# A change to a kernel

A Trainium2 kernel in raw Bass. Each change is traced through the code before it is run; then its result is given, and at the end why.

## The inputs

From the reference program:

~~~python
kernel_name = 'mk_decoder_preln_d1_seqx_r4_b651c7'
~~~

The reference program's inputs, by name, type and shape:

~~~text
x: float32 [8, 256, 256]
ctx_1024: float32 [8, 256, 256]
L0_attn_Wq: float32 [256, 256]
L0_attn_bq: float32 [256]
L0_attn_Wk: float32 [256, 256]
L0_attn_bk: float32 [256]
L0_attn_Wv: float32 [256, 256]
L0_attn_bv: float32 [256]
L0_attn_Wo: float32 [256, 256]
L0_attn_bo: float32 [256]
L0_xattn_wq_w: float32 [256, 256]
L0_xattn_wq_b: float32 [256]
L0_xattn_wk_w: float32 [256, 256]
L0_xattn_wk_b: float32 [256]
L0_xattn_wv_w: float32 [256, 256]
L0_xattn_wv_b: float32 [256]
L0_xattn_wc_w: float32 [256, 256]
L0_xattn_wc_b: float32 [256]
L0_ffn_Wr: float32 [256, 8]
L0_ffn_br: float32 [8]
L0_ffn_W1: float32 [8, 256, 1024]
L0_ffn_b1: float32 [8, 1024]
L0_ffn_W2: float32 [8, 1024, 256]
L0_ffn_b2: float32 [8, 256]
~~~

## The kernel

This version passes the check below. Parts that the changes do not touch are left out, as marked.

~~~python
from contextlib import ExitStack
import numpy as np
import concourse.bass as bass
from concourse import mybir
F32 = mybir.dt.float32
F16 = mybir.dt.float16
I32 = mybir.dt.int32
U32 = mybir.dt.uint32
ALU = mybir.AluOpType
ACT = mybir.ActivationFunctionType
AX = mybir.AxisListType
P = 128
BATCH, SEQ, D = 8, 256, 256
H, DH = 16, 16
KD = D // P
T = SEQ // P
NT = BATCH * T
PAIRS = H // 2
QUADS = H // 4
STACK = 64
E, TOP, DFF = 8, 2, 1024
KF = DFF // P
WSCALE = 256.0
GSCALE = 4096.0
TOKENS = BATCH * SEQ
NB = (TOKENS * TOP) // P + E - 1
ROWS = TOKENS + P
EPS = 1e-5
SCALE = float(DH) ** -0.5
THETA = 10000.0
ROW_MAX = 32
U_XNT, U_QK, U_V, S1_USES = 0, (1, 2), (3, 4), 5
# ... lines 33 to 38 stand in the diff
    angles = np.arange(SEQ, dtype=np.float32)[:, None] * freqs[None, :]
    cos, sin = np.cos(angles), np.sin(angles)
    return (np.concatenate([cos, cos], 1).astype(np.float32),
            np.concatenate([-sin, sin], 1).astype(np.float32))
def head_cumsum_matrix():
    f = np.arange(D)
    same = (f[:, None] % DH) == (f[None, :] % DH)
    return (same & (f[:, None] // DH <= f[None, :] // DH)).astype(np.float32)
def routing_constants():
    e, p = np.arange(E), np.arange(P)[:, None]
    before = np.concatenate([e[None, :] < e[:, None], e[None, :] <= e[:, None]])
    columns = {
        "experts": e, "positions": np.arange(P), "blocks": np.arange(NB + 1), "block_floors": P * np.arange(TOKENS // P),
        "before": before.reshape(-1),
        "tokens": P * np.arange(NT)[None, :] + p - TOKENS,
        "spare_row": p,
    }
    return {k: np.broadcast_to(v, (P, v.shape[-1])).astype(np.float32) for k, v in columns.items()}
def routing_columns():
    widths = {k: v.shape[1] for k, v in routing_constants().items()}
    starts = np.cumsum([0, *widths.values()]).tolist()
    return starts[-1], {k: (at, n) for (k, n), at in zip(widths.items(), starts)}
def rank_matrices():
    p = np.arange(P)
    return np.concatenate([p[:, None] < p[None, :], np.ones((P, P), bool)], 1).astype(np.float16)
def build(nc, x, ctxT, w_qkv, b_qkv, w_o, b_o, wx_q, wx_k, wx_v, wx_c, bx_q, bx_k, bx_v, bx_c,
          wr, br, w1, b1, w2, b2, cos, sin, cumsum_m, ident, rank_m, route_c, spare_x, spare_rows, rows, out):
    with ExitStack() as ctx:
        scope = ctx
        def sb(name, shape, dt=F32):
            return scope.enter_context(nc.sbuf_tensor(name, shape, dt))
        def sem(name):
            return ctx.enter_context(nc.semaphore(name))
        X = sb("X", [P, NT * D])
        wxq_sb = sb("wxq_sb", [P, KD, D])
        wxkv_sb = sb("wxkv_sb", [P, 2, KD, D])
        wxc_sb = sb("wxc_sb", [P, KD, D])
        bxq_sb = sb("bxq_sb", [P, KD])
        bxk_sb = sb("bxk_sb", [P, KD])
        bxv_sb = sb("bxv_sb", [P, KD])
        bxc_sb = sb("bxc_sb", [P, D])
        cum_sb = sb("cum_sb", [P, KD, D])
        wr_sb = sb("wr_sb", [P, KD, E])
        br_sb = sb("br_sb", [P, E])
        b1_sb = sb("b1_sb", [P, E * KF])
# ... lines 84 to 95 stand in the diff
        staged = [sb(f"staged{i}", [P, DFF]) for i in range(2)]
        XC = 4 * P
        NC = TOKENS // XC
        TC = XC // P
        PIECES = [*((c * TC, TC) for c in range(NC - 1)), *((NT - n * T, T) for n in (2, 1))]
        NP = len(PIECES)
        below = ctx.enter_context(ExitStack())
        scope = below
        kv = sb("kv", [P, NC, KD, XC])
        weights_in = [*staged, *(kv[:, c].rearrange("p k s -> p (k s)") for c in range(2))]
        attention = ctx.enter_context(ExitStack())
        scope = attention
        xn = sb("xn", [P, T, D])
        xnT = sb("xnT", [P, KD, SEQ])
        qk = sb("qk", [P, T, 2 * D])
        rot_c = sb("rot_c", [P, T, 2 * D])
        rot_s = sb("rot_s", [P, T, 2 * D])
        roped = rot_c
        wqkv_sb = sb("wqkv_sb", [P, KD, 3 * D])
        bqkv_sb = sb("bqkv_sb", [P, 3 * D])
        v_raw = sb("v_raw", [P, T, D])
        k_stack = sb("k_stack", [P, T, H, STACK], F16)
        cos_sb = sb("cos_sb", [P, T, DH])
        sin_sb = sb("sin_sb", [P, T, DH])
        q_stack = [sb(f"q_stack{i}", [P, T, H, STACK], F16) for i in range(2)]
        qT = sb("qT", [P, PAIRS, SEQ], F16)
        mx = sb("mx", [P, T, H])
        wo_sb = sb("wo_sb", [P, QUADS, D])
        bo_sb = sb("bo_sb", [P, D])
        qmT = sb("qmT", [P, PAIRS, SEQ], F16)
        kT = [sb(f"kT{i}", [P, H, SEQ], F16) for i in range(2)]
        v1 = [sb(f"v1{i}", [P, T, H, 2 * DH]) for i in range(2)]
        probs = [sb(f"probs{i}", [P, 4, SEQ]) for i in range(2)]
        o_rows = sb("o_rows", [P, 2 * SEQ // 32, 32])
        rsums = sb("rsums", [P, 2 * SEQ // 32])
        oT = sb("oT", [P, QUADS, SEQ])
        attention.close()
        early = W1[:, E // 2:, :, :, :].rearrange("p e k h n -> p (e k h n)").bitcast(F32).rearrange(
            "p (b k s) -> p b k s", k=KD, s=XC)
        ctx_sb = [early[:, c] for c in range(NC)]
        k_exp = [early[:, NC + i] for i in range(2)]
        k_relu = [early[:, NC + 2 + i] for i in range(2)]
        x3T = wxkv_sb[:, :, :, :].rearrange("p w k n -> p (w k n)").rearrange("p (k s) -> p k s", s=XC)
        cross = ctx.enter_context(ExitStack())
        scope = cross
        xn2 = sb("xn2", [P, TC, D])
        xT = sb("xT", [P, KD, XC])
# ... lines 143 to 285 left out
        ranks_done = sem("ranks_done")
        routed = sem("routed")
        gates_split = sem("gates_split")
        table_ready = sem("table_ready")
        high_gates = sem("high_gates")
        pos_ready = sem("pos_ready")
        table_done = sem("table_done")
        experts_ready = sem("experts_ready")
        ids_ready = sem("ids_ready")
        ids_copied = sem("ids_copied")
        xg_transposed = sem("xg_transposed")
        xgT_moved = sem("xgT_moved")
        first_done = sem("first_done")
        gelu_done = sem("gelu_done")
        hi_split = sem("hi_split")
        lo_split = sem("lo_split")
        second_done = sem("second_done")
        gated_b2_ready = sem("gated_b2_ready")
        y_ready = sem("y_ready")
        added = sem("added")
        w1_copied = sem("w1_copied")
        gathered = [sem(f"gathered{i}") for i in range(2)]
        w_loaded = [sem(f"w_loaded{i}") for i in range(4)]
        w_scaled = sem("w_scaled")
        w_high = sem("w_high")
        w_low = sem("w_low")
        second_low_dve = sem("second_low_dve")
        X_ORDER = [("xT", 0, 0, 0), ("xT", 0, 1, 0), ("q", 0, 0, 0), ("q", 0, 1, 0), ("xT", 1, 0, 0), ("xT", 1, 1, 0),
                   ("q", 1, 0, 0), ("q", 1, 1, 0),
                   ("xT", 2, 0, 1), ("xT", 2, 1, 2), ("wc", 0, 0, 0), ("wc", 0, 1, 1), ("q", 2, 0, 2), ("q", 2, 1, 0),
                   ("wc", 1, 0, 1), ("wc", 1, 1, 2), ("x3T", 0, 0, 0), ("x3T", 0, 1, 1), ("xT", 3, 0, 3), ("xT", 3, 1, 4),
                   ("logits", 0, 0, 2), ("q", 3, 0, 0), ("q", 3, 1, 1), ("wc", 2, 0, 5), ("wc", 2, 1, 6),
                   ("xT", 4, 0, 3), ("xT", 4, 1, 4), ("q", 4, 0, 2), ("q", 4, 1, 0), ("x3T", 1, 0, 1), ("x3T", 1, 1, 5),
                   ("wc", 3, 0, 6), ("logits", 1, 0, 3), ("wc", 4, 0, 4), ("x3T", 2, 0, 2), ("x3T", 2, 1, 0),
                   ("logits", 2, 0, 1), ("x3T", 3, 0, 5), ("x3T", 3, 1, 6), ("logits", 3, 0, 2),
                   ("x3T", 4, 0, 3), ("x3T", 4, 1, 4), ("logits", 4, 0, 0)]
        def x_use(what, c, part=0):
            n = [u[:3] for u in X_ORDER].index((what, c, part))
            bank = X_ORDER[n][3]
            return n, bank, sum(u[3] == bank for u in X_ORDER[:n])
        def x_arrived(eng, what, c, part=0):
            n, bank, _ = x_use(what, c, part)
            eng.wait_ge(x_done, n + 1)
            return x_ps[bank], x_moved[bank]
        def x_left(eng, what, c, part=0):
            _, bank, before = x_use(what, c, part)
            eng.wait_ge(x_moved[bank], before + 1)
# ... lines 333 to 339 stand in the diff
        def beside(c):
            n = PIECES[c][1]
            return slice(n, 2 * n) if c == NP - 1 else slice(0, n)
        def tokens_beside(c):
            return slice(beside(c).start * P, beside(c).stop * P)
        SHARERS = NP - 2
        def mixing_rows(c):
            return xn2[:, beside(c), :]
        def normalised(which, c):
            return mixing_rows(c) if which == 2 or c == NC - 2 else xn3[:, beside(c), :]
        def row_parts(c):
            return q_relu[:, :, :].rearrange("p k s -> p (k s)").bitcast(F16).rearrange(
                "p (t d) -> p t d", t=TC) if c == NC - 2 else xs[:, beside(c), :]
        def chunk_rows(c):
            first, n = PIECES[c]
            return X[:, first * D:(first + n) * D].rearrange("p (t d) -> p t d", d=D)
        def dram_rows(array, c):
            first, n = PIECES[c]
            return array[first * P:(first + n) * P, :].rearrange("(t p) d -> p t d", p=P)
        def mixture(c, m):
            first, n = PIECES[c]
            return kv[:, first // TC, m, first % TC * P:(first % TC + n) * P]
        def halves(c):
            return range(PIECES[c][1] // 2)
        def s2_slot(b, u):
            return u % 2, S2_USES // 2 * b + u // 2
        def at(eng, count):
            return count if isinstance(count, int) else eng.to_reg(count)
        def seq_rows(b):
            return X[:, bass.ds(b % BATCH * (T * D), T * D)].rearrange("p (t d) -> p t d", t=T)
        def nothing(n):
            pass
        def iterations(eng, step, keys=(nothing, nothing), mixing=(nothing, nothing)):
            step(-2, 0, (True, False, False), keys[0])
            step(-1, 1, (True, True, False), keys[1])
            with eng.Fori(0, (BATCH - 2) // 2) as two:
                step(2 * two, 0, (True, True, True), nothing)
                step(2 * two + 1, 1, (True, True, True), nothing)
            step(BATCH - 2, 0, (False, True, True), mixing[0])
            step(BATCH - 1, 1, (False, False, True), mixing[1])
        def expert_pair(eng, two):
            pair = eng.value_load(expert_pairs[0:1, bass.ds(two, 1)], min_val=0, max_val=E * E - 1)
            return pair % E, pair // E
        def blocks_in_turn(eng, step, experts_of=None):
            def pair(two):
                return (None, None) if experts_of is None else expert_pair(eng, two + experts_of // 2)
            def steps(two):
                e = pair(two)
                step(two, 0, 3, e[0])
                step(two, 1, 3, e[1])
            steps(0)
            with eng.Fori(1, (NB - 3) // 2) as two:
                steps(two)
            last = (NB - 3) // 2
            e = pair(last)
            step(last, 0, 2, e[0])
            step(last, 1, 1, e[1])
            e = pair(last + 1) if experts_of == 0 else e
            step(last + 1, 0, 0, e[0])
        def second_place(u):
            return u % len(weights_in)
        def second_loads(u):
            return u // len(weights_in) + 1 + (E if second_place(u) < KD else 0)
        DVE_HALVES = (1, 3, 5, 7, 12, 13)
        def pool_halves(u):
            return u - sum(d < u for d in DVE_HALVES)
        def second_split(eng, u):
            if u in DVE_HALVES:
                eng.wait_ge(second_low_dve, DVE_HALVES.index(u) + 1)
            else:
                eng.wait_ge(w_low, 2 * E + pool_halves(u) + 1)
        def second_half(weights, u):
            return weights[:, u // 2, (u % 2) * KF // 2:(u % 2 + 1) * KF // 2]
        def loaded_half(u):
            return weights_in[second_place(u)][:, :].rearrange("p (k n) -> p k n", n=D)
        LN0, XN0 = BATCH + 1, T * (BATCH + 1)
        block = ctx.enter_context(nc.Block())
        @block.sync
        def _(sp):
            xv = x.rearrange("(t p) d -> p t d", p=P)
            Xv = X[:, :].rearrange("p (t d) -> p t d", d=D)
            sp.dma_start(Xv[:, 0:T, :], xv[:, 0:T, :]).then_inc(x0_loaded, 16)
            sp.dma_start(id_sb[:, :], ident).then_inc(x0_loaded, 16)
            sp.dma_start(wqkv_sb[:, :, :], w_qkv.rearrange("(k p) n -> p k n", p=P)).then_inc(wqkv_loaded, 16)
            sp.dma_start(bqkv_sb[:, :], b_qkv.partition_broadcast(P)).then_inc(wqkv_loaded, 16)
            sp.dma_start(cos_sb[:, :, :], cos.rearrange("(t p) n -> p t n", p=P)).then_inc(wqkv_loaded, 16)
            sp.dma_start(sin_sb[:, :, :], sin.rearrange("(t p) n -> p t n", p=P)).then_inc(wqkv_loaded, 16)
            def load_context(c):
                sp.dma_start(ctx_sb[c], ctxT[:, c * XC:(c + 1) * XC].rearrange("(k p) n -> p k n", p=P)
                             ).then_inc(ctx_loaded[c], 16)
            for dst, src in ((wxkv_sb[:, 0], wx_k), (cum_sb[:, :, :], cumsum_m), (wxkv_sb[:, 1], wx_v)):
                sp.dma_start(dst, src.rearrange("(k p) n -> p k n", p=P)).then_inc(keys_loaded, 16)
            for dst, src in ((bxk_sb, bx_k), (bxv_sb, bx_v)):
                sp.dma_start(dst[:, :], src.rearrange("(k p) -> p k", p=P),
                             allow_slow_non_contiguous=True).then_inc(keys_loaded, 16)
            load_context(0)
            load_context(1)
            sp.dma_start(Xv[:, T:NT, :], xv[:, T:, :]).then_inc(x_loaded, 16)
            sp.dma_start(bo_sb[:, :], b_o.partition_broadcast(P)).then_inc(wo_loaded, 16)
            for k in range(KD):
                sp.dma_start(staged[k][:, :], w1[0, k * P:(k + 1) * P, :]).then_inc(w_loaded[k], 16)
            for c in range(2, NC):
                load_context(c)
            sp.dma_start(wo_sb[:, :, :], w_o.rearrange("(k p) n -> p k n", p=P)).then_inc(wo_loaded, 16)
            for dst, src in ((wxq_sb, wx_q), (wxc_sb, wx_c), (wr_sb, wr)):
                sp.dma_start(dst[:, :, :], src.rearrange("(k p) n -> p k n", p=P)).then_inc(cross_loaded, 16)
            for dst, src in ((bxq_sb, bx_q), (b1_sb, b1)):
                sp.dma_start(dst[:, :], src.rearrange("(k p) -> p k", p=P),
                             allow_slow_non_contiguous=True).then_inc(cross_loaded, 16)
            for dst, src in ((bxc_sb, bx_c), (br_sb, br)):
                sp.dma_start(dst[:, :], src.partition_broadcast(P)).then_inc(cross_loaded, 16)
            sp.dma_start(out[TOKENS:, :], spare_x).then_inc(spare_stored, 16)
            sp.dma_start(rows[TOKENS:, :], spare_rows).then_inc(spare_stored, 16)
# ... lines 453 to 457 left out
            def second_layer(u):
                place = second_place(u)
                if u >= len(weights_in):
                    second_split(sp, u - len(weights_in))
                elif place < KD:
                    sp.wait_ge(w_low, 2 * E - KD + place + 1)
                else:
                    for half in range(2):
                        n, _, _ = x_use("wc", place - KD, half)
                        sp.wait_ge(x_done, n + 1)
                sp.dma_start(loaded_half(u), second_half(w2.rearrange("e (k p) n -> p e k n", p=P), u)).then_inc(w_loaded[place], 16)
# ... lines 469 to 478 left out
            second_layer(0)
            second_layer(1)
            store_x(0)
            second_layer(2)
            second_layer(4)
            second_layer(5)
            second_layer(3)
            store_x(1)
            store_rows(0)
            second_layer(6)
# ... lines 489 to 493 left out
            second_layer(7)
# ... lines 495 to 498 left out
            for u in range(8, 2 * E):
                second_layer(u)
# ... lines 501 to 510 left out
        def _(pool):
            nc.gpsimd.memset(minus_half[:, :], -0.5).then_inc(half_set, 1)
            pool.wait_ge(half_set, 1)
            def inverse_deviation(n, stats_done, of):
# ... lines 515 to 518 left out
                nc.gpsimd.tensor_scalar(var_eps[:, c], mv[:, of, 1], EPS, None, ALU.add).then_inc(var_ready, 1)
# ... lines 520 to 529 left out
                nc.gpsimd.tensor_tensor(rstd[:, of], guess[:, c], newton[:, 2, c], ALU.mult).then_inc(ln_rstd, 1)
# ... lines 531 to 569 left out
            def shift(b, o, t):
                last_two = [s2_slot(b, U_SC[g]) for g in (PAIRS * t + PAIRS - 2, PAIRS * t + PAIRS - 1)]
                moved = [at(pool, n + 1) for _, n in last_two]
                pool.wait_ge(half_set, 1)
                for (bank, _), n in zip(last_two, moved):
# ... lines 575 to 582 left out
            def chunk_deviation(which, c):
                n, before, of = ln_use(which, c)
                inverse_deviation(LN0 + n, XN0 + before + PIECES[c][1], of)
            def add_cross_bias(c):
                pool.wait_ge(cross_loaded, CROSS_LOADS)
                pool.wait_ge(xc_normed, tiles_to(c))
                nc.gpsimd.tensor_tensor(chunk_rows(c), chunk_rows(c), bxc_sb[:, :].unsqueeze(1).to_broadcast([P, PIECES[c][1], D]),
# ... lines 590 to 595 left out
            def second_low(u):
                pool.wait_ge(w_high, 2 * E + u + 1)
                nc.gpsimd.tensor_tensor(second_half(W2[:, :, :, 1, :], u), loaded_half(u), second_half(W2[:, :, :, 0, :], u),
                                        ALU.subtract).then_inc(w_low, 1)
            def low_rows(c):
                pool.wait_ge(x3_high, c + 1)
                rows_of = row_parts(c)
                nc.gpsimd.tensor_tensor(rows_of[:, :, D:], normalised(3, c), rows_of[:, :, 0:D], ALU.subtract).then_inc(x3_low, 1)
# ... lines 604 to 621 left out
                if stages[1]:
                    shift(j + 1, 1 - o, 1)
                if stages[0]:
                    inverse_deviation(j + 3, T * (j + 3) + T, slice(0, T))
                also(3)
            def first_keys(n):
                if n == 2:
                    ratios(0)
                if n == 3:
                    ratios(1)
            def last_keys(n):
                if n == 2:
                    ratios(2)
                if n == 3:
                    ratios(3)
            def first_mixing(n):
                if n == 0:
                    chunk_deviation(2, 0)
                    chunk_deviation(2, 1)
                if n == 1:
                    add_cross_bias(0)
                if n == 2:
                    mix(0)
                if n == 3:
                    chunk_deviation(2, 2)
                    add_cross_bias(1)
            def last_mixing(n):
                if n == 0:
                    mix(1)
                    chunk_deviation(2, 3)
                if n == 1:
                    add_cross_bias(2)
                    second_low(0)
                    chunk_deviation(3, 0)
                if n == 2:
                    add_cross_bias(3)
                    mix(2)
                    chunk_deviation(3, 1)
                    second_low(2)
            for stack in (*q_stack, k_stack):
                nc.gpsimd.memset(stack[:, :, :, ROW_MAX:ROW_MAX + DH], 0.0).then_inc(stacks_cleared, 1)
            pool.wait_ge(stacks_cleared, 3)
            nc.gpsimd.memset(k_stack[:, :, :, ROW_MAX:ROW_MAX + 1], 1.0).then_inc(consts_set, 1)
            for i in range(2):
                nc.gpsimd.memset(v1[i][:, :, :, DH:], 1.0).then_inc(consts_set, 1)
            pool.wait_ge(consts_set, 3)
# ... lines 668 to 682 stand in the diff
            second_low(4)
            second_low(6)
            for u in (*range(8, 12), 14, 15):
                second_low(u)
            pool.wait_ge(rows_stored, 16 * NP)
            pool.wait_ge(x_stored, 16 * NP)
            pool.wait_ge(spare_stored, 32)
            pool.wait_ge(experts_ready, 2)
            pool.wait_ge(ids_ready, 1)
            def gather(i, o, copies):
                if not isinstance(i, int) or i >= 2:
                    pool.wait_ge(half_set, 1)
                    pool.wait_ge(xg_transposed, at(pool, i - 1))
                nc.gpsimd.tensor_copy(gather_ids[o][:, :], block_rows[:, bass.ds(i, 1)]).then_inc(ids_copied, 1)
                copied = at(pool, copies + 1)
                pool.wait_ge(half_set, 1)
                pool.wait_ge(ids_copied, copied)
                nc.gpsimd.indirect_dma_start(xg[o][:, :], None, rows, bass.IndirectOffsetOnAxis(ap=gather_ids[o][:, :], axis=0)
                                             ).then_inc(gathered[o], 16)
            def gate_b2(i, o):
                e = pool.value_load(block_expert[0:1, bass.ds(i, 1)], min_val=0, max_val=E - 1)
                if not isinstance(i, int) or i >= 2:
                    pool.wait_ge(half_set, 1)
                    pool.wait_ge(y_ready, at(pool, i - 1))
                nc.gpsimd.tensor_tensor(gated_b2[o][:, :].unsqueeze(1), b2_sb[:, bass.ds(e, 1), :],
                                        block_gates[:, bass.ds(i, 1)].unsqueeze(2).to_broadcast([P, 1, D]),
                                        ALU.mult).then_inc(gated_b2_ready, 1)
            def add(i, o, copies):
                nc.gpsimd.tensor_copy(add_ids[o][:, :], block_rows[:, bass.ds(i, 1)]).then_inc(ids_copied, 1)
                copied, have, before = at(pool, copies + 1), at(pool, i + 1), at(pool, 16 * i)
                pool.wait_ge(half_set, 1)
                pool.wait_ge(ids_copied, copied)
                pool.wait_ge(y_ready, have)
                pool.wait_ge(added, before)
                nc.gpsimd.indirect_dma_start(out, bass.IndirectOffsetOnAxis(ap=add_ids[o][:, :], axis=0), y[o][:, :], None,
                                             compute_op=ALU.add).then_inc(added, 16)
            def block_step(two, o, ahead, e):
                i = 2 * two + o
                if ahead >= 3:
                    gather(i + 3, 1 - o, 3 + 2 * i)
                if ahead >= 1:
                    gate_b2(i + 1, 1 - o)
                add(i, o, 2 * i + 4 if ahead >= 3 else i + NB)
            for i in range(3):
                gather(i, i % 2, i)
            pool.wait_ge(b2_loaded, 16)
            pool.wait_ge(ids_ready, 3)
            gate_b2(0, 0)
            blocks_in_turn(pool, block_step)
        @block.scalar
        def _(act):
            act.wait_ge(x0_loaded, 32)
            nc.scalar.copy(id16[:, :], id_sb[:, :]).then_inc(id16_ready, 1)
# ... lines 736 to 749 left out
            def move_even_kT(b, o, r):
                bank, _ = s2_slot(b, U_KT[r])
# ... lines 752 to 755 left out
            def move_qmT(b, o, t):
                bank, _ = s2_slot(b, U_RT[t])
# ... lines 758 to 773 left out
            def second_layer(u):
                place = second_place(u)
                high = second_half(W2[:, :, :, 0, :], u)
                act.wait_ge(w_loaded[place], 16 * second_loads(u))
                if u in DVE_HALVES:
                    nc.scalar.activation(high, loaded_half(u), ACT.Copy, scale=WSCALE).then_inc(w_high, 1)
                else:
                    nc.scalar.activation(loaded_half(u), loaded_half(u), ACT.Copy, scale=WSCALE).then_inc(w_scaled, 1)
                    act.wait_ge(w_scaled, 2 * E + pool_halves(u) + 1)
                    nc.scalar.copy(high, loaded_half(u)).then_inc(w_high, 1)
# ... lines 784 to 792 left out
            def move_xT(c):
                for k in range(KD):
# ... lines 795 to 797 left out
                    nc.scalar.copy(xT[:, k, tokens_beside(c)], src[:, 0:PIECES[c][1] * P]).then_inc(moved, 1)
            def query_parts(c):
                act.wait_ge(cross_loaded, CROSS_LOADS)
                for m in range(KD):
# ... lines 802 to 804 left out
                    elu_parts(src[:, 0:PIECES[c][1] * P], bxq_sb[:, m:m + 1], q_exp[:, m, tokens_beside(c)], q_relu[:, m, tokens_beside(c)]).then_inc(moved, 1)
            def move_x3T(c):
                for k in range(KD):
# ... lines 808 to 810 left out
                    nc.scalar.copy(x3T[:, k, tokens_beside(c)], src[:, 0:PIECES[c][1] * P]).then_inc(moved, 1)
# ... lines 812 to 850 left out
                also(10)
            def first_keys(n):
                if n == 1:
                    key_parts(0)
                if n == 5:
                    key_parts(1)
                if n == 10:
                    key_parts(2)
            def last_keys(n):
                if n == 5:
                    key_parts(3)
            def first_mixing(n):
                if n == 3:
                    move_xT(0)
                if n == 5:
                    query_parts(0)
                if n == 8:
                    move_xT(1)
                if n == 10:
                    query_parts(1)
            def last_mixing(n):
                if n == 2:
                    move_xT(2)
                if n == 4:
                    act.wait_ge(v_ready, BATCH)
                    second_layer(0)
                if n == 5:
                    second_layer(1)
                if n == 6:
                    query_parts(2)
                if n == 9:
                    move_x3T(0)
                if n == 10:
                    high_rows(0)
                    second_layer(2)
            act.wait_ge(consts_set, 3)
            iterations(act, step, (first_keys, last_keys), (first_mixing, last_mixing))
            act.wait_ge(o_moved, 1 + O_USES * BATCH)
            move_xT(3)
            query_parts(3)
            move_xT(4)
            second_layer(3)
            query_parts(4)
            move_x3T(1)
            high_rows(1)
            second_layer(4)
            move_x3T(2)
# ... lines 898 to 913 stand in the diff
                e = act.value_load(block_expert[0:1, bass.ds(i, 1)], min_val=0, max_val=E - 1)
                for m in range(KF):
                    have = at(act, 2 * i + m // (KF // 2) + 1)
                    split = at(act, 2 * i - 2)
                    act.wait_ge(consts_set, 3)
                    act.wait_ge(first_done, have)
                    if m == 0 and (not isinstance(i, int) or i >= 2):
                        act.wait_ge(lo_split, split)
                    nc.scalar.activation(hid[o][:, m, :], hid_ps[o][:, m, :], ACT.Gelu_apprx_tanh,
                                         bias=b1_sb[:, bass.ds(e * KF + m, 1)], scale=1 / WSCALE).then_inc(gelu_done, 1)
            def block_step(two, o, ahead, e):
                if ahead >= 1:
                    hidden(2 * two + o + 1, 1 - o)
            hidden(0, 0)
            blocks_in_turn(act, block_step)
        @block.vector
        def _(dve):
            def statistics(b):
                rows = seq_rows(b)
                if not isinstance(b, int) or b > 0:
                    dve.wait_ge(x_loaded, 16)
                for t in range(T):
                    nc.vector.bn_stats(stats[:, t, :], rows[:, t, :]).then_inc(ln_stats, 1)
                for t in range(T):
                    have = at(dve, T * b + t + 1)
                    dve.wait_ge(x0_loaded, 32)
                    dve.wait_ge(ln_stats, have)
                    nc.vector.bn_aggr(mv[:, t, :], stats[:, t, :]).then_inc(ln_mv, 1)
            def normalise(b):
                rows = seq_rows(b)
                dve.wait_ge(ln_rstd, b + 1)
                for t in range(T):
                    nc.vector.tensor_scalar(xn[:, t, :], rows[:, t, :], mv[:, t, 0:1], rstd[:, t:t + 1],
                                            ALU.subtract, ALU.mult).then_inc(xn_ready, 1)
            def add_bias(b, t):
                dve.wait_ge(s1_done, S1_USES * b + U_QK[t] + 1)
                nc.vector.tensor_tensor(qk[:, t, :], s1_ps[:, :], bqkv_sb[:, 0:2 * D], ALU.add).then_inc(s1_moved, 1)
            def rotate_swapped(b, t):
                dve.wait_ge(s1_moved, S1_USES * b + U_QK[t] + 1)
                src = qk[:, t, :].rearrange("p (h two e) -> p h two e", two=2, e=DH // 2)
                dst = rot_s[:, t, :].rearrange("p (h two e) -> p h two e", two=2, e=DH // 2)
                sn = sin_sb[:, t, :].rearrange("p (two e) -> p two e", two=2)
                for half in range(2):
                    last = nc.vector.tensor_tensor(
                        dst[:, :, half, :], src[:, :, 1 - half, :],
                        sn[:, half, :].unsqueeze(1).to_broadcast([P, 2 * H, DH // 2]), ALU.mult)
                last.then_inc(rot_s_ready, 1)
            def move_qT(b, r):
                bank, _ = s2_slot(b, U_QT[r])
# ... lines 963 to 965 left out
            def move_odd_kT(b, o, r):
                bank, _ = s2_slot(b, U_KT[r])
# ... lines 968 to 971 left out
            def maxima(b, first, count):
                for g in range(first, first + count):
                    t, pair = divmod(g, PAIRS)
                    bank, _ = s2_slot(b, U_SC[g])
# ... lines 976 to 998 left out
            def second_low(u):
                dve.wait_ge(w_high, 2 * E + u + 1)
                nc.vector.scalar_tensor_tensor(second_half(W2[:, :, :, 1, :], u), loaded_half(u), WSCALE,
                                               second_half(W2[:, :, :, 0, :], u), ALU.mult,
                                               ALU.subtract).then_inc(second_low_dve, 1)
# ... lines 1004 to 1017 left out
            def chunk_statistics(which, c):
                _, before, of = ln_use(which, c)
                if which == 3:
                    for half in halves(c):
                        x_left(dve, "wc", c, half)
                for t in range(PIECES[c][1]):
                    nc.vector.bn_stats(stats[:, t, :], chunk_rows(c)[:, t, :]).then_inc(ln_stats, 1)
                for t in range(PIECES[c][1]):
                    dve.wait_ge(ln_stats, XN0 + before + t + 1)
                    nc.vector.bn_aggr(mv[:, of.start + t, :], stats[:, t, :]).then_inc(ln_mv, 1)
            def normalise_chunk(which, c):
                n, _, of = ln_use(which, c)
                dst, normed = normalised(which, c), (xc_normed if which == 2 else x3_normed)
                if which == 2 and c == 0:
                    dve.wait_ge(s1_done, S1_USES * BATCH)
                elif which == 2:
                    x_arrived(dve, "xT", min(c, SHARERS) - 1, KD - 1)
                elif c == NC - 2:
                    x_arrived(dve, "xT", NP - 1, KD - 1)
                elif c > 0:
                    last = 0 if c == 1 else 1
                    x_arrived(dve, "x3T", last, KD - 1)
                    dve.wait_ge(x3_low, last + 1)
                dve.wait_ge(ln_rstd, LN0 + n + 1)
                for t in range(PIECES[c][1]):
                    i = of.start + t
                    nc.vector.tensor_scalar(dst[:, t, :], chunk_rows(c)[:, t, :], mv[:, i, 0:1], rstd[:, i:i + 1],
                                            ALU.subtract, ALU.mult).then_inc(normed, 1)
# ... lines 1046 to 1056 left out
            def choose(c):
                src, moved = x_arrived(dve, "logits", c)
                first, n = PIECES[c]
# ... lines 1060 to 1147 left out
            def first_mixing(n):
                if n == 0:
                    chunk_statistics(2, 0)
                if n == 1:
                    normalise_chunk(2, 0)
                    chunk_statistics(2, 1)
                if n == 3:
                    normalise_chunk(2, 1)
                if n == 6:
                    query_heads(0)
                if n == 7:
                    chunk_statistics(2, 2)
                if n == 9:
                    normalise_chunk(2, 2)
                if n == 10:
                    query_heads(1)
            def last_mixing(n):
                if n == 0:
                    dve.wait_ge(o_moved, 1 + O_USES * (BATCH - 1))
                    chunk_statistics(2, 3)
                if n == 2:
                    normalise_chunk(2, 3)
                if n == 3:
                    cross_residual(0)
                if n == 4:
                    chunk_statistics(3, 0)
                    normalise_chunk(3, 0)
                if n == 6:
                    query_heads(2)
                if n == 7:
                    cross_residual(1)
                    chunk_statistics(3, 1)
                    second_low(1)
            for i in range(2):
                heads = kT[i][:, :, :].rearrange("p h s -> p (h s)").bitcast(F32).rearrange("p (a two s) -> p a two s", two=2, a=PAIRS)
                nc.vector.memset(heads[0:64, :, 1, :], 0.0).then_inc(keys_cleared, 1)
                nc.vector.memset(heads[64:128, :, 0, :], 0.0).then_inc(keys_cleared, 1)
            dve.sem_inc(o_moved, 1)
            dve.wait_ge(x0_loaded, 32)
            statistics(0)
            normalise(0)
            dve.wait_ge(wqkv_loaded, 64)
            dve.wait_ge(consts_set, 3)
            iterations(dve, step, (first_keys, last_keys), (first_mixing, last_mixing))
            dve.wait_ge(o_moved, 1 + O_USES * BATCH)
            chunk_statistics(2, 4)
# ... lines 1194 to 1217 stand in the diff
            by_choice = [P, TOP, NT, E]
            nc.vector.tensor_tensor(v_gap[:, :], top_v[:, 1, :], top_v[:, 0, :], ALU.subtract).then_inc(gap_ready, 1)
            nc.vector.memset(oh_any[:, NT, :], 0.0).then_inc(choices_ready, 1)
            nc.vector.tensor_tensor(oh[:, :, :, :], top_e[:, :, :].unsqueeze(3).to_broadcast(by_choice),
                                    const("experts").unsqueeze(1).unsqueeze(1).to_broadcast(by_choice),
                                    ALU.is_equal).then_inc(routed, 1)
            dve.wait_ge(routed, 1)
            nc.vector.tensor_tensor(oh_any[:, 0:NT, :], oh[:, 0], oh[:, 1], ALU.add).then_inc(choices_ready, 1)
            dve.wait_ge(gap_exp, 1)
            nc.vector.tensor_scalar(v_sum[:, :], v_exp[:, :], 1.0, None, ALU.add).then_inc(routed, 1)
            dve.wait_ge(routed, 2)
            nc.vector.reciprocal(gates[:, 0, :], v_sum[:, :]).then_inc(routed, 1)
            dve.wait_ge(routed, 3)
            nc.vector.tensor_tensor(gates[:, 1, :], v_exp[:, :], gates[:, 0, :], ALU.mult).then_inc(routed, 1)
            all_gates = gates[:, :, :].rearrange("p k t -> p (k t)")
            dve.wait_ge(routed, 4)
            nc.vector.tensor_scalar(gate_parts[:, 0, :], all_gates, GSCALE, None, ALU.mult).then_inc(gates_split, 1)
            dve.wait_ge(gates_split, 1)
            nc.vector.scalar_tensor_tensor(gate_parts[:, 1, :], all_gates, GSCALE, gate_parts[:, 0, :],
                                           ALU.mult, ALU.subtract).then_inc(gates_split, 1)
            dve.wait_ge(ranks_done, 1)
            floors = [P, E, TOKENS // P]
            nc.vector.tensor_tensor(above[:, :, :], rank_ps[:, NT, :].unsqueeze(2).to_broadcast(floors),
                                    const("block_floors").unsqueeze(1).to_broadcast(floors), ALU.is_gt).then_inc(routed, 1)
            dve.wait_ge(routed, 5)
            nc.vector.reduce_sum(expert_blocks[:, :], above[:, :, :], AX.X).then_inc(routed, 1)
            dve.wait_ge(routed, 6)
            nc.vector.tensor_tensor(bounds_of[:, :, :], const("before").rearrange("p (w e) -> p w e", e=E),
                                    expert_blocks[:, :].unsqueeze(1).to_broadcast([P, 2 * E, E]), ALU.mult).then_inc(routed, 1)
            dve.wait_ge(routed, 7)
            nc.vector.reduce_sum(bounds[:, :], bounds_of[:, :, :], AX.X).then_inc(routed, 1)
            dve.wait_ge(routed, 8)
            nc.vector.scalar_tensor_tensor(place_of[:, :, :], bounds[:, 0:E].unsqueeze(1).to_broadcast([P, NT, E]), float(P),
                                           rank_ps[:, 0:NT, :], ALU.mult, ALU.add).then_inc(routed, 1)
            dve.wait_ge(routed, 9)
            nc.vector.tensor_tensor(oh_place[:, :, :, :], oh[:, :, :, :], place_of[:, :, :].unsqueeze(1).to_broadcast(by_choice),
                                    ALU.mult).then_inc(routed, 1)
            dve.wait_ge(routed, 10)
            nc.vector.reduce_sum(place[:, :], oh_place[:, :, :, :].rearrange("p k t e -> p (k t) e"), AX.X).then_inc(routed, 1)
            dve.wait_ge(routed, 11)
            nc.vector.tensor_copy(place_i[:, :], place[:, :]).then_inc(routed, 1)
            dve.wait_ge(routed, 12)
            nc.vector.tensor_scalar(block_i[:, :], place_i[:, :], P.bit_length() - 1, None,
                                    ALU.logical_shift_right).then_inc(routed, 1)
            dve.wait_ge(routed, 13)
            nc.vector.tensor_copy(block_f[:, :], block_i[:, :]).then_inc(routed, 1)
# ... lines 1264 to 1330 left out
            def gated_output(i, o):
                have, before = at(dve, i + 1), at(dve, 16 * i - 16)
# ... lines 1333 to 1335 left out
                if not isinstance(i, int) or i >= 2:
                    dve.wait_ge(added, before)
# ... lines 1338 to 1354 left out
            second_low(12)
            second_low(13)
# ... lines 1357 to 1360 left out
        def _(pe):
# ... lines 1362 to 1473 left out
            def x_bank(what, c, part=0):
                _, bank, before = x_use(what, c, part)
                if before > 0:
                    pe.wait_ge(x_moved[bank], before)
# ... lines 1478 to 1484 left out
            def transpose_rows(what, c, k):
# ... lines 1486 to 1488 left out
                for t in range(PIECES[c][1]):
                    last = nc.tensor.transpose(bank[:, t * P:(t + 1) * P], src[:, t, k * P:(k + 1) * P], id_sb[:, :])
                last.then_inc(x_done, 1)
            def project_queries(c, m):
# ... lines 1493 to 1495 left out
                project_features(x_bank("q", c, m)[:, 0:PIECES[c][1] * P], m, wxq_sb, xT[:, :, tokens_beside(c)]).then_inc(x_done, 1)
# ... lines 1497 to 1505 left out
            def router_values(c):
# ... lines 1507 to 1510 left out
                for t in range(PIECES[c][1]):
# ... lines 1512 to 1688 left out
            def second_layer(i, o, e):
                w = W2[:, bass.ds(e, 1), :, :, :]
                if not isinstance(i, int) or i >= 2:
                    pe.wait_ge(y_ready, i - 1)
                for k in range(KF):
                    if k % (KF // 2) == 0:
                        pe.wait_ge(lo_split, 2 * i + k // (KF // 2) + 1)
                    for n, (wp, hp) in enumerate(PASSES):
                        last = nc.tensor.matmul(y_ps[o], (hid_hi, hid_lo)[hp][o][:, k, :], w[:, 0, k, wp, :],
                                                start=(k + n == 0), stop=(n == 2 and k == KF - 1))
                last.then_inc(second_done, 1)
            def block_step(two, o, ahead, e):
# ... lines 1701 to 1705 left out
                second_layer(i, o, e)
# ... lines 1707 to 1709 left out
            second_split(pe, DVE_HALVES[-1])
# ... lines 1711 to 1750 left out
~~~

## The check

Each version is built for the chip and then run in the instruction-level simulator with its race detector on. The run must end, and the outputs must be finite and agree with the reference within bounds. A version can fail by a data race, a semaphore race, a deadlock, NaN or inf, wrong values, a read of memory that it has not written, or a refusal by the build. The simulator fills memory that was never written with NaN and refuses most reads of bytes that still belong to an earlier tile.

## Change 1, to the kernel above

~~~diff
--- before.py
+++ after.py
@@ -33,6 +33,7 @@
 U_QT, U_KT, U_RT, S2_USES = (0, 1), (2, 3), (18, 21), 22
 U_SC = [u for u in range(4, S2_USES) if u not in U_RT]
 U_WO, O_USES = 2, 3
+LN_SETS = 3
 GROUPS = QUADS * T
 def rope_tables():
     freqs = np.arange(DH // 2, dtype=np.float32) * np.float32(1.0 / THETA)
@@ -84,12 +85,12 @@
         id_sb = sb("id_sb", [P, P])
         id16 = sb("id16", [P, P], F16)
         stats = sb("stats", [P, 4, 6])
-        mv = sb("mv", [P, 2 * 4, 2])
+        mv = sb("mv", [P, LN_SETS * 4, 2])
         var_eps = sb("var_eps", [P, 4])
         minus_half = sb("minus_half", [P, 4])
         guess = sb("guess", [P, 4])
         newton = sb("newton", [P, 3, 4])
-        rstd = sb("rstd", [P, 2 * 4])
+        rstd = sb("rstd", [P, LN_SETS * 4])
         top_v = sb("top_v", [P, TOP, NT])
         top_e = sb("top_e", [P, TOP, NT])
         W1 = sb("W1", [P, E, KD, 2, DFF], F16)
@@ -333,7 +334,7 @@
         LN_ORDER = [(2, 0), (2, 1), (2, 2), (2, 3), (3, 0), (3, 1), (2, 4), (3, 2), (3, 3), (3, 4)]
         def ln_use(which, c):
             n = LN_ORDER.index((which, c))
-            base, before = n % 2 * 4, sum(PIECES[p][1] for _, p in LN_ORDER[:n])
+            base, before = n % LN_SETS * 4, sum(PIECES[p][1] for _, p in LN_ORDER[:n])
             return n, before, slice(base, base + PIECES[c][1])
         def tiles_to(c):
             return sum(PIECES[c])
@@ -668,15 +669,15 @@
             inverse_deviation(0, T, slice(0, T))
             pool.wait_ge(wqkv_loaded, 64)
             iterations(pool, step, (first_keys, last_keys), (first_mixing, last_mixing))
+            chunk_deviation(2, 4)
             low_rows(0)
-            chunk_deviation(2, 4)
             mix(3)
             add_cross_bias(4)
-            low_rows(1)
+            chunk_deviation(3, 2)
             mix(4)
-            chunk_deviation(3, 2)
             chunk_deviation(3, 3)
             chunk_deviation(3, 4)
+            low_rows(1)
             low_rows(2)
             low_rows(3)
             low_rows(4)
@@ -898,16 +899,12 @@
             high_rows(2)
             move_x3T(3)
             high_rows(3)
-            second_layer(5)
             move_x3T(4)
             high_rows(4)
-            second_layer(6)
-            second_layer(7)
-            second_layer(8)
-            second_layer(9)
+            second_layer(5)
             act.wait_ge(gap_ready, 1)
             nc.scalar.activation(v_exp[:, :], v_gap[:, :], ACT.Exp).then_inc(gap_exp, 1)
-            for u in range(10, 2 * E):
+            for u in range(6, 2 * E):
                 second_layer(u)
             act.wait_ge(experts_ready, 2)
             def hidden(i, o):
@@ -1194,24 +1191,22 @@
             choose(0)
             query_heads(3)
             normalise_chunk(2, 4)
-            normalise_chunk(3, 1)
             cross_residual(2)
             chunk_statistics(3, 2)
+            normalise_chunk(3, 1)
             query_heads(4)
-            second_low(3)
-            normalise_chunk(3, 2)
             cross_residual(3)
             chunk_statistics(3, 3)
+            normalise_chunk(3, 2)
             choose(1)
             cross_residual(4)
+            chunk_statistics(3, 4)
             normalise_chunk(3, 3)
-            chunk_statistics(3, 4)
             choose(2)
             normalise_chunk(3, 4)
-            second_low(5)
             choose(3)
+            second_low(3)
             choose(4)
-            second_low(7)
             dve.wait_ge(route_loaded, 32)
             dve.wait_ge(best_kept, 2 * NP)
             dve.wait_ge(x3_low, SHARERS)
~~~

### Trace

1. The hunks, in order.
- New constant `LN_SETS = 3`.
- `mv` grows from 8 to 12 pairs (64 to 96 bytes per partition) and `rstd` from 8 to 12 floats (32 to 48 bytes).
- `ln_use` takes its base as `n % LN_SETS * 4`, which touches columns of `mv` and `rstd`.
- Pool tail: `chunk_deviation(2, 4)` now precedes `low_rows(0)`, `chunk_deviation(3, 2)` precedes `mix(4)`, and `low_rows(1)` follows `chunk_deviation(3, 4)`. The semaphores include `ln_rstd`, `x3_low` and `var_ready`.
- ACT tail: `second_layer(6..9)` moves behind `act.wait_ge(gap_ready, 1)`, and the loop becomes `range(6, 2 * E)`. This touches `w_high`, `w_scaled` and `loaded_half(u)`.
- DVE tail: normalisations and statistics are reordered, `second_low(3)` moves after `choose(3)`, and the calls `second_low(5)` and `second_low(7)` disappear. This touches `second_low_dve` and `W2`.

2. Sizes. `mv` and `rstd` grow by 48 bytes per partition together, before any allocator padding. The total cannot be formed from the printed lines, and the growth is small. The operands keep dtype and engine, so no new legality question arises.

3. LN slots. `LN_ORDER` gives n = 0..9 and bases n%3*4:
- (2,0) 0, (2,1) 4, (2,2) 8, (2,3) 0, (3,0) 4
- (3,1) 8, (2,4) 0, (3,2) 4, (3,3) 8, (3,4) 0

The largest slice is 8..12, inside 12 columns. Is a slot overwritten while still needed? On DVE:
- (2,4) reuses base 0 from (2,3), which `normalise_chunk(2, 3)` read in `last_mixing` at n==2.
- (3,2) reuses base 4 from (3,0), normalised at n==4.
- (3,3) reuses base 8 from (3,1). `normalise_chunk(3, 1)` now stands before `normalise_chunk(3, 2)` but after `chunk_statistics(3, 2)`. The statistics of (3,3) are issued after `chunk_statistics(3, 2)` and, in the new text, before `normalise_chunk(3, 2)`.

The last point needs the order read again. The new order is: residual 2, statistics(3,2), normalise(3,1), query_heads(4), residual 3, statistics(3,3), normalise(3,2), choose(1), residual 4, statistics(3,4), normalise(3,3). Normalise(3,1) does precede statistics(3,3). Statistics(3,4) writes base 0, last read by normalise(2,4), which is earlier. In DVE's order every reuse follows its reader, and the `bn_aggr` that reuses a slot of `mv` waits on `ln_stats` for a `bn_stats` issued after that reader. Pool writes `rstd` only after the statistics count of the new piece, which lies behind the old reader. No overwrite is found.

4. Pool order. `ln_rstd` counts must follow `LN_ORDER`. Pool issues (2,3), (3,0), (3,1), then (2,4), (3,2), (3,3), (3,4), which is that order. DVE statistics run (2,3), (3,0), (3,1), (2,4), (3,2), (3,3), (3,4), also matching.

5. Does the late `low_rows(1)` form a cycle? NC = 2048/512 = 4 and NP = 5. `normalise_chunk(3, 2)` has c == NC - 2 and takes the branch `x_arrived(dve, "xT", NP - 1, KD - 1)`, so it does not wait on `x3_low`. `normalise_chunk(3, 3)` waits `x3_low >= 2`, which is `low_rows(1)`. Pool reaches that after `chunk_deviation(3, 4)`, which needs statistics(3,4). DVE now issues statistics(3,4) before normalise(3,3), so this edge is satisfied. `choose(1)` comes before statistics(3,4) and needs logits(1). In `X_ORDER` logits(1) follows x3T(1) and wc(3,0), fed by `mix(3)`, which Pool runs early. The waits inside `router_values` are left out; no printed line makes it depend on `low_rows(1)`.

6. ACT reorder. `second_layer(5)` needs `w_loaded[1]`, whose load has SP wait on `second_split(sp, 1)`, meaning `second_low_dve >= 1`. `second_low(1)` in `last_mixing` supplies it. ACT then waits `gap_ready`, which DVE raises after `choose(4)` and its waits on `route_loaded`, `best_kept` and `x3_low`. None of the printed waits needs halves 6 and up.

`second_low(3)` waits `w_high >= 16 + 4 = 20`. ACT issues `second_layer(3)` before `move_x3T(1)`, so that arrives.

7. Who now raises `second_low_dve`? Before the change the DVE calls were u = 1 (`last_mixing`), 3, 5, 7 (tail), and 12, 13 (lines 1355 and 1356): six increments. `DVE_HALVES = (1, 3, 5, 7, 12, 13)` has six entries and is unchanged. The final PE wait `second_split(pe, DVE_HALVES[-1])` asks for index 5 + 1 = 6, so six calls were the whole set.

After the change the calls are 1, 3, 12, 13, which is four increments. Could halves 5 and 7 have gone elsewhere? The diff adds no other `second_low` on DVE. Pool's list is 0, 2, 4, 6, 8 to 11, 14, 15, unchanged. ACT still treats 5 and 7 as DVE halves through `if u in DVE_HALVES`. The low parts of halves 5 and 7 in `W2[:, :, :, 1, :]` have no printed writer.

8. The first place to stop, by hand.
- SP at u = 7: `second_split(sp, 3)` waits `second_low_dve >= 2`. Calls 1 and 3 give 2, so it passes.
- SP at u = 8: Pool half 4, passes after Pool's `second_low(4)`.
- SP at u = 9: `second_split(sp, 5)` waits `second_low_dve >= DVE_HALVES.index(5) + 1 = 3`. The third increment can come only from `second_low(12)`.
- DVE at `second_low(12)`: `dve.wait_ge(w_high, 2 * E + 12 + 1)` = 29.
- ACT at `second_layer(9)`: place 1, waits `w_loaded[1] >= 16 * (9 // 4 + 1 + 8)` = 176. That needs SP's load of u = 9, which has not been issued. `w_high` stays at 16 + 9 = 25.

SP waits on DVE, DVE on ACT, and ACT on SP. The cycle closes on every schedule.

9. Even without that cycle, PE would wait for 6 with at most 4 increments available. The unwritten W2 halves would be read only beyond that wait, so a read of unwritten memory is not met first. Loaded buffers 5 and 7 are likewise not overwritten, because SP stops at u = 9.

10. Weighing. The third LN set and the reordered normalisations hold on the printed lines. The dropped `second_low(5)` and `second_low(7)` leave `second_low_dve` at 2 while SP asks for 3, a certain stop in the second-layer weight pipeline. The forecast is that the run never ends.

Verdict before the run: it deadlocks (chance of passing: 2 in 100).

### Result

The version deadlocked.

~~~text
DeadlockException: Deadlock detected!
simulate(): machine quiescent with 30 timeline(s) still parked — deadlock:
  core 0 I-156: parked on SemWait { wait: SyncWait { sync_type: semaphore, id: 207, ant_name: Some("second_low_dve"), wait_mode: sem_ge_imm, wait_value: Some(3), wait_reg: None }, receive_overhead_ns: 0 }
  core 0 I-1628: parked on SemWait { wait: SyncWait { sync_type: semaphore, id: 201, ant_name: Some("w_loaded1"), wait_mode: sem_ge_imm, wait_value: Some(176), wait_reg: None }, receive_overhead_ns: 8 }
  core 0 I-3254: parked on SemWait { wait: SyncWait { sync_type: semaphore, id: 187, ant_name: Some("xg_transposed"), wait_mode: sem_ge_imm, wait_value: Some(1), wait_reg: None }, receive_overhead_ns: 7 }
[cut]
~~~

## Trying a fix

Steps 7 and 8 hold: `second_low_dve` is wanted at 3 by SP for u = 9, and `w_loaded1` at 176 by ACT for the same half. The cut message also shows `xg_transposed` at 1, likely DVE before `second_low(12)`. Both dropped calls must therefore return earlier, with `second_low(7)` behind the `gap_ready` increment.

~~~diff
--- before.py
+++ after.py
@@ -1208,4 +1208,5 @@
             second_low(3)
             choose(4)
+            second_low(5)
             dve.wait_ge(route_loaded, 32)
             dve.wait_ge(best_kept, 2 * NP)
@@ -1231,4 +1232,5 @@
             nc.vector.scalar_tensor_tensor(gate_parts[:, 1, :], all_gates, GSCALE, gate_parts[:, 0, :],
                                            ALU.mult, ALU.subtract).then_inc(gates_split, 1)
+            second_low(7)
             dve.wait_ge(ranks_done, 1)
             floors = [P, E, TOKENS // P]
~~~

Half 5 needs `w_high` 22, which ACT supplies before it waits for `gap_ready`. Half 7 needs 24, which ACT supplies after the exponential that DVE has already let through. The calls give counts 3 and 4 for the loads of u = 9 and u = 11, and six in all for PE. No space changes. What remains is a fault behind the stop, in the expert blocks, or a left-out dependency of ACT on later routing; both look unlikely. Chance of passing: 88 in 100.

The patched version passed the check.

The run confirms that both DVE calls, so placed, end the stop; the patched version was not run on a chip. It cures the fault: halves 5 and 7 have a writer again. It keeps the third LN set, the new orders and ACT's halves 6 to 9 behind `gap_ready`; DVE makes six calls again, as before the change. "Must therefore return" is too strong: by the printed lines, taking 5 and 7 out of `DVE_HALVES` and giving Pool both halves, in order, would mend it too. The left-out lines could still hold a count that it changes. The reading of `xg_transposed` guesses at left-out lines, and neither hunk was run alone.

## Why change 1 failed

The rule comes from the code: a `wait_ge` needs increments that can precede it, and `second_split` turns a half's place in `DVE_HALVES` into that count. Before the change every entry of the list had its DVE call, in list order, and each call stood where ACT could already have raised `w_high` for it. A chip would hang too (not run); the Trainium skill's hang guide lists unsatisfiable semaphore waits as a cause.

The trace in hindsight. The forecast was right. Step 7 decided it by counting four remaining calls against six list entries, and step 8 turned that into the waits of SP and ACT that the message shows.

Step 8 places DVE at `second_low(12)` although lines before that call are left out. The third parked instruction waits for `xg_transposed` >= 1, and its engine is not named, so where DVE stood stays open. The cycle does not depend on it, since `w_high` cannot reach 29 either way.

Step 3's claim about Pool's `rstd` writes, step 5's about the router and step 9's that PE reads the unwritten W2 halves only beyond its wait rest partly on left-out lines. The third LN set and the reordered normalisations stay in the patched version, whose pass supports them in the simulator only. Step 9's second shortfall is gone as well: PE still waits for 6, and six calls now raise the count.

To carry over. When calls that raise a semaphore are deleted or moved to another engine, check that the list from which waits derive their counts and engine names exactly the remaining calls, in their issue order, and that each part of the buffer still has a writer. When a call is put back, check too that the increments it waits for can come before it at its new place.
